# A change to a kernel

A Trainium2 kernel in raw Bass. Each change is traced through the code before it is run; then its result is given, and at the end why.

## The inputs

From the reference program:

~~~python
kernel_name = 'mk_metaformer_d2_conv_nhwc96_3df3f2'
~~~

The reference program's inputs, by name, type and shape:

~~~text
x: float32 [32, 56, 56, 96]
L0_conv_w_f: float32 [96, 195]
L0_conv_b_f: float32 [195]
L0_conv_w_ft: float32 [96, 99]
L0_conv_b_ft: float32 [99]
L0_conv_k_sp0: float32 [3, 3, 1, 96]
L0_conv_k_sp1: float32 [5, 5, 1, 96]
L0_conv_k_t0: float32 [3, 1, 96]
L0_conv_k_t1: float32 [5, 1, 96]
L0_conv_w_h: float32 [96, 96]
L0_conv_b_h: float32 [96]
L0_conv_w_ht: float32 [96, 96]
L0_conv_b_ht: float32 [96]
L0_conv_w_proj: float32 [96, 96]
L0_conv_b_proj: float32 [96]
L0_ffn_W1: float32 [384, 96]
L0_ffn_b1: float32 [384]
L0_ffn_W2: float32 [96, 384]
L0_ffn_b2: float32 [96]
L1_conv_kernel: float32 [5, 5, 96]
L1_conv_alpha: float32 [1, 1]
L1_conv_bias: float32 [1, 1]
L1_ffn_W1: float32 [384, 96]
L1_ffn_b1: float32 [384]
L1_ffn_W2: float32 [96, 384]
L1_ffn_b2: float32 [96]
~~~

## The kernel

This version passes the check below. Parts that the changes do not touch are left out, as marked.

~~~python
from contextlib import ExitStack
import concourse.bass as bass
from concourse import mybir
ALU = mybir.AluOpType
ACT = mybir.ActivationFunctionType
AX = mybir.AxisListType
F32 = mybir.dt.float32
F16 = mybir.dt.float16
FP8 = mybir.dt.float8e5
C = 96
T = 8
VIDEOS = 4
W = 56
ROW_PAIRS = W // 2
POS = 2 * W
TOK = T * POS
HALF = TOK // 2
TP = 128
TPOS = TP // T
TT = POS // TPOS
CG = C + 3
HID = 4 * C
HB = HID // 128
TPITCH = 160
TROW = TPITCH + TP
TSTRIP = TP - 1 + TROW
DEEP = 4
KC = 3 * POS
STRIP = KC + POS - 1
EDGES = {0: 0, 1: 1, W - 2: 3, W - 1: 4}
INNER = 2
GROUP = 16
STRIPS = 5
EPS_C, EPS_T = 1e-6, 1e-5
START = 1
def after(eng, sm, value):
    if value > 0:
        eng.wait_ge(sm, START + value)
def channels(eng, count, lead, body, unroll=4):
    def straight(k):
        body(k, k % unroll, lambda s: 0 <= k + s < count)
    first = (count - lead) % unroll
    for k in range(-lead, first):
        straight(k)
    with eng.Fori(0, (count - lead) // unroll) as turn:
        for i in range(unroll):
            body(unroll * turn + (first + i), (first + i) % unroll, lambda s: True)
    for k in range(count - lead, count):
        straight(k)
def metaformer(nc, x, w_f, b_f, w_ft, b_ft, k_sp0, k_sp1, k_t0, k_t1, w_h, b_h, w_ht, b_ht,
               w_proj, b_proj, ffn, l1_kernel, l1_alpha, l1_bias, identity, frame_mean, out):
    q_dram = nc.dram_tensor("q_scratch", (VIDEOS * ROW_PAIRS, C, TOK), F32).ap()
    strip_t = nc.dram_tensor("strip_t", (C, TSTRIP), F32).ap()
    strip_s = nc.dram_tensor("strip_s", (C, 3, STRIPS, STRIP), F32).ap()
    band_t = nc.dram_tensor("band_t", (C, TP, TROW), F32).ap()
    band_s = [nc.dram_tensor(f"band_s{i}", (C, W, KC + W), F32).ap() for i in range(2)]
    band_s += [nc.dram_tensor("band_s2", (C, POS, KC), F32).ap()]
# ... lines 58 to 60 left out
    def place(name, shape, dt):
        size = {F32: 4, F16: 2, FP8: 1}[dt]
        for d in shape[1:]:
            size *= d
        t = nc.alloc_sbuf_tensor_at(name, shape, dt, offset=cursor[0])
        cursor[0] += size + (-size) % 32
        return t
    spat = place("spat", [POS, T, ROW_PAIRS, CG], F32)
    second = place("second", [TP, T * ROW_PAIRS * C], F32)
    temp = second[:, 0:TT * ROW_PAIRS * CG].rearrange("p (k c) -> p k c", c=CG)
    xn1 = second[0:POS, :].rearrange("p (k t c) -> p t k c", t=T, c=C)
# ... lines 72 to 75 left out
    wproj = place("wproj", [C + 1, C], F32)
    ident = place("ident", [TP, TP], F32)
    ident8 = place("ident8", [POS, POS], FP8)
    tmean = place("tmean", [TP, TP], F32)
    cols = place("cols", [POS, 6], F32)
    ones, alpha, gate_bias, gate_bias1, eps_c, eps_t = (cols[:, i:i + 1] for i in range(6))
# ... lines 82 to 114 left out
    cursor[0] = phase_base
    b_wt = place("b_wt", [TP, DEEP, TROW], F32)
    b_w0 = place("b_w0", [POS, DEEP, KC], F32)
    b_w1 = place("b_w1", [POS, DEEP, KC], F32)
    NT, NS = TT * ROW_PAIRS, T * ROW_PAIRS
    g1t = place("g1t", [TP, 2, NT], F32)
    g2t = place("g2t", [TP, 2, NT], F32)
    p1t = place("p1t", [TP, 2, NT], F32)
    p2t = place("p2t", [TP, NT], F32)
    acct = place("acct", [TP, 2, NT], F32)
    g1s = place("g1s", [POS, 2, T, ROW_PAIRS], F32)
    p1s = place("p1s", [POS, 2, T, ROW_PAIRS], F32)
    b_tx = place("b_tx", [TP, 2, NT], F32)
    b_sx = place("b_sx", [POS, DEEP, T, ROW_PAIRS], F32)
    tgate2 = place("tgate2", [TP, NT], F32)
    sgate = b_sx[:, 2:4]
    g_x = b_sx
# ... lines 132 to 146 left out
    with ExitStack() as ctx:
        def sem(name):
            return ctx.enter_context(nc.semaphore(name))
        ps = ctx.enter_context(nc.psum_tensor("ps", [128, 8, 512], F32))
        frames = lambda bank: ps[0:POS, bank, 0:NS].rearrange("p (t k) -> p t k", t=T)
        g2s = [frames(3), frames(5)]
        g3t = [ps[:, 4, 0:NT], ps[:, 6, 0:NT]]
# ... lines 154 to 156 left out
        F_TR, F_Y, X, Y, Z = 3, 4, 5, 6, 7
# ... lines 158 to 164 left out
            def __init__(self, p, slot=0):
                self.slot = slot
                self.stats = sem(p + "_stats")
                self.sd = sem(p + "_sd")
                self.centred = sem(p + "_centred")
                self.rstd = sem(p + "_rstd")
                self.normed = sem(p + "_normed")
# ... lines 172 to 193 left out
        c_trs, c_trt, c_sT_ready, c_tT_ready = sem("c_trs"), sem("c_trt"), sem("c_sT_ready"), sem("c_tT_ready")
        c_ms, c_mt, c_qm_done, c_prod_done, c_proj, c_out = (sem(n) for n in ("c_mod_s", "c_mod_t", "c_q_mod_s", "c_product", "c_projected", "c_out"))
        c_ones = sem("c_ones_rows")
        class Ffn:
            def __init__(self, p):
                self.tr = sem(p + "_transposed")
                self.xT = sem(p + "_xT_ready")
                self.h_mm = sem(p + "_hidden_mm")
                self.h16 = sem(p + "_hidden_fp16")
                self.relu = sem(p + "_relu")
                self.h8 = [sem(p + f"_hidden_fp8_{h}") for h in range(2)]
                self.y_mm = sem(p + "_y_mm")
                self.y16 = sem(p + "_y_fp16")
                self.yb = sem(p + "_y_biased")
                self.out = sem(p + "_out")
# ... lines 209 to 213 left out
        N_CONST = 4
        R = ROW_PAIRS
        def wait_all(eng, *pairs):
            for sm, val in pairs:
                eng.wait_ge(sm, START + val)
        def after_rows1(eng, v):
            wait_all(eng, *((sm, 2 * R * v + 2 * R) for sm in (a_q_out, a_s_out, a_t_out)),
                     *((a_q_stored[u], 16 * (R // 2) * (v + 1)) for u in range(2)))
            if v > 0:
                wait_all(eng, (sF[1].out, 2 * R * v), *((f_stored[u], 16 * (R // 2) * v) for u in range(2)))
        def after_B(eng, v):
            wait_all(eng, (b_outs, C * v + C), (b_outt, C * v + C), (b_sum, C * v + C))
        def after_rows2(eng, v):
            wait_all(eng, (c_out, 2 * R * v + 2 * R), (sF[0].out, 2 * R * v + 2 * R), (nD.normed, R * v + R))
        def after_G(eng, v):
            wait_all(eng, (g_out, C * v + C))
        def norm_stats(dve, s, n, src):
            after(dve, s.normed, n - 1)
            for i in range(T // 2):
                op = nc.vector.bn_stats(stats[:, s.slot + n % 2, i, :], src[:, 2 * i:2 * i + 2, :].rearrange("p t c -> p c t"))
            op.then_inc(s.stats, 1)
        moment = lambda i, m: stats[:, i, :, :].rearrange("p i (g m) -> p (i g) m", m=3)[:, :, m]
        wide = lambda a: a.unsqueeze(2).to_broadcast([POS, T, C])
        def norm_sd(act, s, n, eps):
            i = s.slot + n % 2
            after(act, s.stats, n + 1)
            nc.scalar.activation(st_rstd[:, i, :], moment(i, 2), ACT.Sqrt, bias=eps[:], scale=1.0 / C).then_inc(s.sd, 1)
        def norm_rstd(dve, s, n):
            i = s.slot + n % 2
            after(dve, s.sd, n + 1)
            nc.vector.reciprocal(st_rstd[:, i, :], st_rstd[:, i, :]).then_inc(s.rstd, 1)
        def norm_centre(pool, s, n, src, dst):
            after(pool, s.stats, n + 1)
            nc.gpsimd.tensor_tensor(dst, src, wide(moment(s.slot + n % 2, 1)), ALU.subtract).then_inc(s.centred, 1)
        def norm_scale(pool, s, n, src, dst, **cast):
            after(pool, s.rstd, n + 1)
            nc.gpsimd.tensor_tensor(dst, src, wide(st_rstd[:, s.slot + n % 2, :]), ALU.mult, **cast).then_inc(s.normed, 1)
# ... lines 251 to 253 left out
        T_HALF = ((0, 4), (4, TT))
        def turns1(v, lead, tail, turn):
            def f(op, r, *h):
                if v > 0 and 0 <= r < R:
                    op(1, R * (v - 1) + r, *h)
            def a(op, r, *h):
                if v < VIDEOS and 0 <= r < R:
                    op(R * v + r, *h)
            for k in range(-lead, R + tail):
                turn(k, f, a)
        def turns2(v, lead, tail, turn):
            def f(op, r, *h):
                if 0 <= r < R:
                    op(0, R * v + r, *h)
            def c(op, r, *h):
                if 0 <= r < R:
                    op(R * v + r, *h)
            for k in range(-lead, R + tail):
                turn(k, f, c)
        def start(eng, *sems):
            for sm in sems:
                eng.sem_inc(sm, START)
        block = ctx.enter_context(nc.Block())
        @block.sync
        def _(sp):
            start(sp, *a_x_in, *a_q_stored, *b_wt_in, *b_w0_in, *b_w1_in, *c_q_in, *c_x_in, *g_w_in, *f_stored)
            row = lambda b: b.rearrange("(o n) -> o n", o=1)
            with nc.allow_non_contiguous_dma(reason="taps and biases across partitions, once"):
# ... lines 282 to 287 left out
                for t, w, b in ((wf, w_f, b_f), (wft, w_ft, b_ft), (wht, w_ht, b_ht), (wproj, w_proj, b_proj)):
                    sp.dma_start(t[0:C, :], w).then_inc(s_load, 16)
                    sp.dma_start(t[C:C + 1, :], row(b)).then_inc(s_load, 16)
                sp.dma_start(ident[:], identity).then_inc(s_load, 16)
                sp.dma_start(tmean[:], frame_mean).then_inc(s_load, 16)
                for l in range(2):
                    w1, b1, w2, b2 = ffn[l]
                    sp.dma_start(p_w1[l][:], w1.rearrange("(m p) c -> p m c", p=128)).then_inc(s_load, 16)
                    sp.dma_start(p_w2[l][:], w2).then_inc(s_load, 16)
                    sp.dma_start(p_b1[l][:], b1.rearrange("(m p) -> p m", p=128)).then_inc(s_load, 16)
                    sp.dma_start(p_b2[l][:], row(b2).to_broadcast([POS, C])).then_inc(s_load, 16)
                sp.dma_start(alpha[:], l1_alpha.to_broadcast([POS, 1])).then_inc(s_load, 16)
                sp.dma_start(gate_bias[:], l1_bias.to_broadcast([POS, 1])).then_inc(s_load, 16)
                sp.wait_ge(s_zero, 1)
                sp.dma_start(wh[CG:CG + 1, :], row(b_h)).then_inc(s_load, 16)
# ... lines 303 to 307 left out
            def band_t_part(q, part):
                n = TP // 4
                src = bass.AP(tensor=strip_t.tensor, offset=GROUP * q * TSTRIP + TP - 1 - n * part,
                              ap=[[TSTRIP, GROUP], [-1, n], [1, TROW]])
                sp.dma_start(band_t[GROUP * q:GROUP * q + GROUP, n * part:n * part + n, :], src).then_inc(s_band[q], 16)
            def band_s_part(i, done, lo, n, r):
                for w, count, strip in [(w, 1, EDGES[w]) for w in EDGES] + [(2, W - 4, INNER)]:
                    src = bass.AP(tensor=strip_s.tensor, offset=((3 * lo + i) * STRIPS + strip) * STRIP + POS - 1 - W * r - w,
                                  ap=[[3 * STRIPS * STRIP, n], [-1, count], [1, KC]])
                    sp.dma_start(band_s[i][lo:lo + n, W * r + w:W * r + w + count, :], src).then_inc(done, 16)
            def band_half_part(i, q, side):
                lo, mid = GROUP * q, W // 2
                edges = [(w, 1, EDGES[w]) for w in EDGES if w // mid == side]
                for w, count, strip in edges + [(max(2, mid * side), mid - 2, INNER)]:
                    src = bass.AP(tensor=strip_s.tensor, offset=((3 * lo + i) * STRIPS + strip) * STRIP + W - 1 - w,
                                  ap=[[3 * STRIPS * STRIP, GROUP], [-1, count], [1, KC + W]])
                    sp.dma_start(band_s[i][lo:lo + GROUP, w:w + count, :], src).then_inc(s_band[q], 16)
            def band_part(part):
                q, i, side = part // 4, part // 2 % 2, part % 2
                band_t_part(q, part % 4)
                band_half_part(i, q, side)
            def load_s(dst, i, k, done):
                for r in range(2):
                    at = W * (1 - r)
                    sp.dma_start(dst[W * r:W * (r + 1)], band_s[i][k, :, at:at + KC]).then_inc(done, 16)
            def load_x(n):
                after(sp, a_tr, 2 * (n - 3) + 2)
                sp.dma_start(a_slot(n), x_rows[n // R, n % R]).then_inc(a_x_in[n % 3], 16)
            def store_q(n):
                after(sp, a_q_out, 2 * n + 2)
                sp.dma_start(q_dram[n], a_q[:, n % 2, :]).then_inc(a_q_stored[n % 2], 16)
            def store_out(l, n):
                after(sp, sF[l].out, 2 * n + 2)
                sp.dma_start(out_rows[n // R, n % R], x_row(n)).then_inc(f_stored[n % 2], 16)
            def load_q(n):
                after(sp, c_qm_done, 2 * (n - 2) + 2)
                sp.dma_start(c_q[:, n % 2, :], q_dram[n]).then_inc(c_q_in[n % 2], 16)
            def load_res(n, h):
                after(sp, c_out, 2 * (n - 1) + h + 1)
                sp.dma_start(c_x[:, 4 * h:4 * h + 4], x_rows[n // R, n % R, :, 4 * h:4 * h + 4]).then_inc(c_x_in[h], 16)
            def rows1(v):
                if v > 0:
                    after_G(sp, v - 1)
                def turn(k, f, a):
                    a(load_x, k + 1)
                    f(store_out, k - 2)
                    a(store_q, k - 2)
                def turn_first(k, f, a):
                    a(load_x, k + 1)
                    a(store_q, k - 2)
                    if 0 <= k + 2 < 24:
                        band_part(k + 2)
                def turn_last(k, f, a):
                    f(store_out, k)
                turns1(v, 8, 8, turn_first if v == 0 else turn_last if v == VIDEOS else turn)
            def video(v, first):
                rows1(v)
                after_rows1(sp, v)
                if first:
                    for q in range(C // GROUP):
                        sp.wait_ge(s_band[q], 16 * 16)
                def phase_b(k, j, live):
                    n = C * v + k
                    if live(4):
                        if live(0):
                            sp.wait_ge(b_s1, START + n + 1)
                        load_s(b_w0[:, j, :], 0, k + 4, b_w0_in[j])
                        if live(0):
                            sp.wait_ge(b_t2, START + n + 1)
                            sp.wait_ge(b_s2, START + n + 1)
                        sp.dma_start(b_wt[:, j], band_t[k + 4]).then_inc(b_wt_in[j], 16)
                        load_s(b_w1[:, j, :], 1, k + 4, b_w1_in[j])
                channels(sp, C, 4, phase_b)
                after_B(sp, v)
                wait_all(sp, (c_rows, 2 * v + 2))
                def turn(k, f, c):
                    c(load_q, k + 1)
                    c(load_res, k, 0)
                    c(load_res, k, 1)
                    if first and 0 <= k - 2 < 12:
                        band_s_part(2, s_band1, GROUP * ((k - 2) // 2), GROUP, k % 2)
                turns2(v, 8, 8, turn)
                after_rows2(sp, v)
                sp.wait_ge(s_band1, 16 * 60)
                def phase_g(k, j, live):
                    if live(4):
                        if live(0):
                            sp.wait_ge(g_mm, START + C * v + k + 1)
                        sp.dma_start(b_w0[:, j, :], band_s[2][k + 4]).then_inc(g_w_in[j], 16)
                channels(sp, C, 4, phase_g)
            video(0, True)
            for v in range(1, VIDEOS):
                video(v, False)
            rows1(VIDEOS)
            for u in range(2):
                sp.wait_ge(f_stored[u], START + 16 * (R // 2) * VIDEOS)
        @block.tensor
        def _(pe):
            start(pe, a_tr, a_q_mm, a_s_mm, a_t_mm, b_t1, b_s1, b_t2, b_s2, b_tm, c_means, c_rows, c_trs, c_trt, c_ms, c_mt, c_proj, g_mm,
                  *(sm for s in sF for sm in (s.tr, s.h_mm, s.y_mm)))
            pe.wait_ge(s_load, 16 * 22)
            for l in range(2):
                for m in range(HB):
                    nc.tensor.transpose(ps[0:C, 2 * l, 128 * m:128 * m + 128], p_w1[l][:, m, :], ident[:]).then_inc(s_wT, 1)
                    nc.tensor.transpose(ps[:, 2 * l + 1, C * m:C * m + C], p_w2[l][:, 128 * m:128 * m + 128], ident[0:C, 0:C]).then_inc(s_wT, 1)
            pe.wait_ge(s_id, 2)
            for i, w in enumerate((wf, wft)):
                nc.tensor.matmul(ps[0:C, 4 + i, 0:w.shape[1]], p_centre[:], w[0:C, :], start=True, stop=True).then_inc(s_cw, 1)
            pe.wait_ge(s_quant, 4)
            pe.wait_ge(s_const, N_CONST)
            def tr_f(l, n, h):
                if h == 0:
                    after(pe, nF[l].normed, n + 1)
                after(pe, sF[l].xT, 2 * n + h)
                for j in range(4):
                    mm = nc.tensor.matmul(ps[0:C, F_TR, POS * j:POS * j + POS], f_x8[:, 4 * h + j, :], ident8[:], start=True, stop=True)
                mm.then_inc(sF[l].tr, 1)
            def hid(l, n, h):
                after(pe, sF[l].xT, 2 * n + h + 1)
                after(pe, sF[l].h16, 2 * n + h)
                for m in range(HB):
                    mm = nc.tensor.matmul(ps[:, m, 0:HALF], w1q[l][:, 128 * m:128 * m + 128], f_xT[:, half(h)], start=True, stop=True)
                mm.then_inc(sF[l].h_mm, 1)
            def y(l, n, h):
                after(pe, sF[l].h8[h], n + 1)
                after(pe, sF[l].y16, 2 * n + h)
                for j in range(4):
                    for m in range(HB):
                        mm = nc.tensor.matmul(ps[0:POS, F_Y, C * j:C * j + C], f_h8[:, h, m, POS * j:POS * j + POS], w2q[l][:, m, :],
                                              start=(m == 0), stop=(m == HB - 1))
                mm.then_inc(sF[l].y_mm, 1)
            def tr_a(n, h):
                if h == 0:
                    after(pe, nA.normed, n + 1)
                    after(pe, a_q_out, 2 * n)
                else:
                    after(pe, a_xT_ready, 2 * n + 1)
                for j in range(4):
                    mm = nc.tensor.transpose(ps[0:C, Z, POS * j:POS * j + POS], a_slot(n)[:, 4 * h + j, :], ident[0:POS, 0:POS])
                mm.then_inc(a_tr, 1)
            def q(n, h):
                after(pe, a_xT_ready, 2 * n + 2)
                after(pe, a_q_out, 2 * n + h)
                nc.tensor.matmul(ps[0:C, Z, 0:HALF], wf[:, 0:C], a_xT[:, half(h)], start=True, stop=True).then_inc(a_q_mm, 1)
            def s_ctx(n, h):
                after(pe, a_xT_ready, 2 * n + h + 1)
                after(pe, a_t_out, 2 * n + h - 1)
                for j in range(4):
                    at = HALF * h + POS * j
                    mm = nc.tensor.matmul(ps[0:POS, X + h, CG * j:CG * j + CG], a_xT[:, at:at + POS], wf[:, C:2 * C + 3], start=True, stop=True)
                mm.then_inc(a_s_mm, 1)
            def t_ctx(n, h):
                after(pe, a_xB_ready, n + 1)
                after(pe, a_s_out, 2 * n + h + 1)
                lo, hi = T_HALF[h]
                for b in range(lo, hi):
                    mm = nc.tensor.matmul(ps[:, X + h, CG * (b - lo):CG * (b - lo) + CG], a_xB[:, TP * b:TP * b + TP], wft[:, :], start=True, stop=True)
                mm.then_inc(a_t_mm, 1)
            def tr_s(n, h):
                if h == 0:
                    after(pe, c_tT_ready, 2 * n)
                else:
                    after(pe, c_sT_ready, 2 * n + 1)
                for j in range(4):
                    mm = nc.tensor.transpose(ps[0:CG, Z, POS * j:POS * j + POS], spat[:, 4 * h + j, n % R, :], ident[0:POS, 0:POS])
                mm.then_inc(c_trs, 1)
            def tr_t(n, h):
                if h == 0:
                    after(pe, c_sT_ready, 2 * n + 2)
                else:
                    after(pe, c_tT_ready, 2 * n + 1)
                lo, hi = T_HALF[h]
                for b in range(lo, hi):
                    mm = nc.tensor.transpose(ps[0:C, Z, TP * (b - lo):TP * (b - lo) + TP], temp[:, TT * (n % R) + b, 0:C], ident[:])
                mm.then_inc(c_trt, 1)
            def mean_rows(v):
                after(pe, c_g3, v + 1)
                for t in range(T):
                    mm = nc.tensor.matmul(ps[0:CG + 1, t // 4, C * (t % 4):C * (t % 4) + C], g3_cols[:, t, :], wh[0:C, :], start=True, stop=True)
                    if t % 4 == 3:
                        mm.then_inc(c_rows, 1)
                after(pe, c_wh_ready, 2 * v + 2)
            def mod_s(n, h):
                if n % R == 0 and h == 0:
                    mean_rows(n // R)
                after(pe, c_sT_ready, 2 * n + h + 1)
                if h == 0:
                    after(pe, c_out, 2 * n - 1)
                else:
                    after(pe, c_qm_done, 2 * n + 1)
                for t in range(4 * h, 4 * h + 4):
                    mm = nc.tensor.matmul(ps[0:C, X, POS * (t % 4):POS * (t % 4) + POS], c_wh[:, t, :], c_sT[:, POS * t:POS * t + POS], start=True, stop=True)
                mm.then_inc(c_ms, 1)
            def mod_t(n, h):
                after(pe, c_tT_ready, 2 * n + 2)
                if h == 0:
                    after(pe, c_out, 2 * n)
                else:
                    after(pe, c_prod_done, 2 * n + 1)
                nc.tensor.matmul(ps[0:C, Y, 0:HALF], wht[:], c_tT[:, half(h)], start=True, stop=True).then_inc(c_mt, 1)
            def proj(n, h):
                after(pe, c_prod_done, 2 * n + 2)
                for j in range(4):
                    at = HALF * h + POS * j
                    mm = nc.tensor.matmul(ps[0:POS, X + h, C * j:C * j + C], c_prod[:, at:at + POS], wproj[:], start=True, stop=True)
                mm.then_inc(c_proj, 1)
            def warm(count):
                for _ in range(count):
                    nc.tensor.matmul(ps[:, F_TR, 0:4 * TP], tmean[:], ident[:].unsqueeze(1).to_broadcast([TP, 4, TP]), start=True, stop=True)
            def rows1(v):
                if v > 0:
                    after_G(pe, v - 1)
                if v < VIDEOS:
                    after(pe, a_ones, 2 * v + 2)
                def turn(k, f, a):
                    f(y, k, 0)
                    a(s_ctx, k - 1, 0)
                    a(tr_a, k, 0)
                    a(s_ctx, k - 1, 1)
                    f(hid, k + 1, 1)
                    f(tr_f, k + 2, 1)
                    f(y, k, 1)
                    a(tr_a, k, 1)
                    a(t_ctx, k - 1, 0)
                    a(q, k, 0)
                    a(t_ctx, k - 1, 1)
                    f(hid, k + 2, 0)
                    a(q, k, 1)
                    f(tr_f, k + 3, 0)
                def turn_first(k, f, a):
                    if 3 <= k < R:
                        warm(12 if k == 3 else 2)
                    a(t_ctx, k - 2, 0)
                    a(tr_a, k - 1, 1)
                    a(t_ctx, k - 2, 1)
                    a(q, k - 1, 0)
                    a(s_ctx, k - 1, 0)
                    a(q, k - 1, 1)
                    a(s_ctx, k - 1, 1)
                    a(tr_a, k, 0)
                def turn_last(k, f, a):
                    f(y, k - 2, 0)
                    f(hid, k, 0)
                    f(tr_f, k + 1, 0)
                    f(y, k - 2, 1)
                    f(hid, k, 1)
                    f(tr_f, k + 1, 1)
                turns1(v, 8, 8, turn_first if v == 0 else turn_last if v == VIDEOS else turn)
            def rows2(v):
                def turn(k, f, c):
                    f(hid, k - 5, 0)
                    c(tr_s, k - 2, 1)
                    f(tr_f, k - 5, 1)
                    c(proj, k - 3, 0)
                    c(tr_t, k - 2, 0)
                    c(proj, k - 3, 1)
                    f(y, k - 6, 0)
                    c(tr_t, k - 2, 1)
                    c(mod_s, k - 2, 0)
                    f(hid, k - 5, 1)
                    c(mod_t, k - 2, 0)
                    f(tr_f, k - 4, 0)
                    c(tr_s, k - 1, 0)
                    f(y, k - 6, 1)
                    c(mod_s, k - 2, 1)
                    c(mod_t, k - 2, 1)
                turns2(v, 8, 8, turn)
            for v in range(VIDEOS):
                rows1(v)
                after_rows1(pe, v)
                def band(bank, w, rhs):
                    o = ps[0:POS, bank, 0:NS].rearrange("p (t k) -> p t k", t=T)
                    for i, off in enumerate((0, -1, 1)):
                        lo, hi = max(0, -off), R - max(0, off)
                        mm = nc.tensor.matmul(o[:, :, lo:hi], w[:, POS * (1 - off):POS * (2 - off)], rhs(lo + off, hi + off),
                                              start=(i == 0), stop=(i == 2))
                    return mm
                def phase_b(k, j, live):
                    n = C * v + k
                    if live(3):
                        b, w = (j + 3) % DEEP, (j + 1) % 2
                        pe.wait_ge(b_wt_in[b], START + 4 * C * v + 4 * (k + 3 - b) + 16)
                        pe.wait_ge(b_tx_in, START + n + 4)
                        pe.wait_ge(b_g1t, START + n + 3)
                        nc.tensor.matmul(ps[:, 0, 0:NT], b_wt[:, b, 0:TP], b_tx[:, w, :],
                                         start=True, stop=True).then_inc(b_t1, 1)
                        pe.wait_ge(b_w0_in[b], START + 8 * C * v + 8 * (k + 3 - b) + 32)
                        pe.wait_ge(b_sx_in, START + n + 4)
                        pe.wait_ge(b_g1s, START + n + 3)
                        band(1, b_w0[:, b], lambda lo, hi: b_sx[:, w, :, lo:hi]).then_inc(b_s1, 1)
                    if live(2):
                        b, u = (j + 2) % DEEP, j % 2
                        pe.wait_ge(b_g1t, START + n + 3)
                        pe.wait_ge(b_g2t, START + n + 2)
                        nc.tensor.matmul(ps[:, 2, 0:NT], b_wt[:, b, TPITCH:TROW], g1t[:, u, :], start=True, stop=True).then_inc(b_t2, 1)
                        pe.wait_ge(b_w1_in[b], START + 8 * C * v + 8 * (k + 2 - b) + 32)
                        pe.wait_ge(b_g1s, START + n + 3)
                        if live(0):
                            pe.wait_ge(b_p2s, START + n + 1)
                            pe.wait_ge(b_sum, START + n + 1)
                        band(3 + 2 * u, b_w1[:, b], lambda lo, hi: g1s[:, u, :, lo:hi]).then_inc(b_s2, 1)
                    if live(1):
                        w = (j + 1) % 2
                        pe.wait_ge(b_g2t, START + n + 2)
                        pe.wait_ge(b_p3t, START + n)
                        nc.tensor.matmul(g3t[w], tmean[:], g2t[:, w, :], start=True, stop=True).then_inc(b_tm, 1)
                channels(pe, C, 3, phase_b)
                after_B(pe, v)
                for t in range(T):
                    mm = nc.tensor.matmul(ps[0:C, F_TR, t:t + 1], sums[:, :, t], ones[:, 0:1], start=True, stop=True)
                mm.then_inc(c_means, 1)
                after(pe, c_ones, 3 * v + 3)
                rows2(v)
                after_rows2(pe, v)
                def phase_g(k, j, live):
                    n = C * v + k
                    if live(2):
                        b = (j + 2) % DEEP
                        pe.wait_ge(g_w_in[b], START + 4 * C * v + 4 * (k + 2 - b) + 16)
                        pe.wait_ge(g_x_in, START + n + 3)
                        if live(-2):
                            pe.wait_ge(g_mul, START + n - 1)
                        band(b, b_w0[:, b], lambda lo, hi: g_x[:, b, :, lo:hi]).then_inc(g_mm, 1)
                channels(pe, C, 2, phase_g)
            rows1(VIDEOS)
        @block.scalar
        def _(act):
            start(act, a_q_out, a_xT_ready, a_xB_ready, b_g1t, b_g1s, b_g2t, b_g2s, b_g3t, b_tx_in, b_sx_in, b_gates, c_g3, c_sT_ready, c_tT_ready, g_gate,
                  *(s.sd for s in (nA, nD, *nF)), *(sm for s in sF for sm in (s.xT, s.h16, s.y16, s.h8[0])), sF[0].h8[1])
            act.wait_ge(s_wT, 12)
            for l in range(2):
                nc.scalar.activation(w1q[l][:], ps[0:C, 2 * l, 0:HID], ACT.Copy, saturate=False).then_inc(s_quant, 1)
                nc.scalar.activation(w2q[l][:], ps[:, 2 * l + 1, 0:HB * C].rearrange("p (m c) -> p m c", m=HB), ACT.Copy, saturate=False).then_inc(s_quant, 1)
            act.wait_ge(s_bias1, 1)
            def sd_f(l, n):
                norm_sd(act, nF[l], n, eps_t)
            def sd_d(n):
                norm_sd(act, nD, n, eps_c)
            def sd_a(n):
                norm_sd(act, nA, n, eps_c)
            def xT_f(l, n, h):
                after(act, sF[l].tr, 2 * n + h + 1)
                after(act, sF[l].h_mm, 2 * n + h - 1)
                nc.scalar.activation(f_xT[:, half(h)], ps[0:C, F_TR, 0:HALF], ACT.Copy, saturate=False).then_inc(sF[l].xT, 1)
            def h16(l, n, h):
                after(act, sF[l].h_mm, 2 * n + h + 1)
                after(act, sF[l].h8[h], n)
                nc.scalar.activation(f_h16[:, h], ps[:, 0:HB, 0:HALF], ACT.Copy).then_inc(sF[l].h16, 1)
            def h8(l, n, h):
                after(act, sF[l].relu, 2 * n + h + 1)
                after(act, sF[l].y_mm, 2 * n + h - 1)
                nc.scalar.activation(f_h8[:, h], f_h16[:, h], ACT.Copy, saturate=False).then_inc(sF[l].h8[h], 1)
            def y16(l, n, h):
                after(act, sF[l].y_mm, 2 * n + h + 1)
                after(act, sF[l].out, 2 * n + h - 1)
                nc.scalar.activation(f_y[:, h], ps[0:POS, F_Y, 0:4 * C].rearrange("p (t c) -> p t c", t=4), ACT.Copy).then_inc(sF[l].y16, 1)
            def xT_a(n, h):
                after(act, a_tr, 2 * n + h + 1)
                after(act, a_q_mm, 2 * n + h - 1)
                after(act, a_s_mm, 2 * n + h - 1)
                after(act, a_xB_ready, n)
                nc.scalar.activation(a_xT[0:C, half(h)], ps[0:C, Z, 0:HALF], ACT.Copy).then_inc(a_xT_ready, 1)
            def xB_a(n):
                after(act, a_xT_ready, 2 * n + 2)
                after(act, a_t_mm, 2 * n)
                nc.scalar.activation(a_xB[0:C, :].rearrange("c (b t j) -> c t b j", t=T, j=TPOS),
                                     a_xT[0:C, :].rearrange("c (t b j) -> c t b j", t=T, j=TPOS), ACT.Copy).then_inc(a_xB_ready, 1)
            def q_out(n, h):
                after(act, a_q_mm, 2 * n + h + 1)
                if h == 0:
                    after(act, a_q_stored[n % 2], 16 * (n // 2))
                nc.scalar.activation(a_q[:, n % 2, half(h)], ps[0:C, Z, 0:HALF], ACT.Copy).then_inc(a_q_out, 1)
            def sT_c(n, h):
                after(act, c_trs, 2 * n + h + 1)
                after(act, c_ms, 2 * n + h - 1)
                nc.scalar.activation(c_sT[0:CG, half(h)], ps[0:CG, Z, 0:HALF], ACT.Copy).then_inc(c_sT_ready, 1)
            def tT_c(n, h):
                after(act, c_trt, 2 * n + h + 1)
                after(act, c_mt, 2 * n)
                lo, hi = T_HALF[h]
                nc.scalar.activation(c_tT[0:C, :].rearrange("p (t b j) -> p b t j", t=T, b=TT)[:, lo:hi],
                                     ps[0:C, Z, 0:TP * (hi - lo)].rearrange("p (b t j) -> p b t j", t=T, j=TPOS), ACT.Copy).then_inc(c_tT_ready, 1)
            def rows1(v):
                if v > 0:
                    after_G(act, v - 1)
                if v < VIDEOS:
                    after(act, a_ones, 2 * v + 2)
                def turn(k, f, a):
                    a(xT_a, k - 1, 1)
                    f(y16, k - 1, 1)
                    f(h8, k, 0)
                    a(q_out, k - 1, 0)
                    a(sd_a, k + 1)
                    f(xT_f, k + 1, 1)
                    f(h16, k + 1, 0)
                    a(q_out, k - 1, 1)
                    a(xB_a, k - 1)
                    f(xT_f, k + 2, 0)
                    f(sd_f, k + 4)
                    f(y16, k, 0)
                    a(xT_a, k, 0)
                    f(h16, k + 1, 1)
                def turn_first(k, f, a):
                    a(q_out, k - 1, 1)
                    a(xT_a, k, 0)
                    a(sd_a, k + 1)
                    a(xT_a, k, 1)
                    a(q_out, k, 0)
                    a(xB_a, k)
                def turn_last(k, f, a):
                    f(h8, k + 2, 0)
                    f(sd_f, k + 5)
                    f(h16, k + 3, 0)
                    f(xT_f, k + 4, 0)
                    f(y16, k + 1, 1)
                    f(xT_f, k + 4, 1)
                    f(h16, k + 3, 1)
                    f(y16, k + 2, 0)
                turns1(v, 8, 8, turn_first if v == 0 else turn_last if v == VIDEOS else turn)
            def rows2(v):
                def turn(k, f, c):
                    f(xT_f, k - 2, 1)
                    f(sd_f, k - 1)
                    c(tT_c, k + 1, 0)
                    f(h16, k - 2, 0)
                    c(tT_c, k + 1, 1)
                    f(h8, k - 3, 1)
                    f(y16, k - 3, 0)
                    f(h16, k - 2, 1)
                    f(xT_f, k - 1, 0)
                    f(y16, k - 3, 1)
                    c(sT_c, k + 2, 0)
                    f(h8, k - 2, 0)
                    c(sT_c, k + 2, 1)
                    c(sd_d, k - 5)
                turns2(v, 8, 8, turn)
            for v in range(VIDEOS):
                rows1(v)
                after_rows1(act, v)
                nc.scalar.activation(sgate.rearrange("p g t k -> p g (t k)"), spat[:, :, :, C:C + 2].rearrange("p t k g -> p g (t k)"),
                                     ACT.Copy).then_inc(b_gates, 1)
                nc.scalar.activation(tgate, temp[:, :, C:C + 2].rearrange("p k g -> p g k"), ACT.Copy).then_inc(b_gates, 1)
                nc.scalar.activation(tgate2[:], temp[:, :, C + 2:C + 3].rearrange("p k g -> p (g k)"), ACT.Copy).then_inc(b_gates, 1)
                def phase_b(k, j, live):
                    n = C * v + k
                    u, w = j % 2, (j + 1) % 2
                    if live(4):
                        at = bass.ds(k + 4, 1)
                        if live(2):
                            act.wait_ge(b_t1, START + n + 3)
                        nc.scalar.activation(b_tx[:, u, :], temp[:, :, at].rearrange("p k o -> p (k o)"), ACT.Copy).then_inc(b_tx_in, 1)
                        if live(2):
                            act.wait_ge(b_s1, START + n + 3)
                        nc.scalar.activation(b_sx[:, u], spat[:, :, :, at].rearrange("p t k o -> p t (k o)"), ACT.Copy).then_inc(b_sx_in, 1)
                    if live(3):
                        act.wait_ge(b_t1, START + n + 4)
                        if live(1):
                            act.wait_ge(b_p1t, START + n + 2)
                            act.wait_ge(b_t2, START + n + 2)
                        nc.scalar.activation(g1t[:, w, :], ps[:, 0, 0:NT], ACT.Gelu).then_inc(b_g1t, 1)
                        act.wait_ge(b_s1, START + n + 4)
                        if live(1):
                            act.wait_ge(b_p1s, START + n + 2)
                            act.wait_ge(b_s2, START + n + 2)
                        nc.scalar.activation(g1s[:, w], frames(1), ACT.Gelu).then_inc(b_g1s, 1)
                    if live(2):
                        act.wait_ge(b_t2, START + n + 3)
                        if live(0):
                            act.wait_ge(b_p2t, START + n + 1)
                            act.wait_ge(b_tm, START + n + 1)
                        nc.scalar.activation(g2t[:, u, :], ps[:, 2, 0:NT], ACT.Gelu).then_inc(b_g2t, 1)
                        act.wait_ge(b_s2, START + n + 3)
                        nc.scalar.activation(g2s[u], g2s[u], ACT.Gelu).then_inc(b_g2s, 1)
                    if live(1):
                        act.wait_ge(b_tm, START + n + 2)
                        nc.scalar.activation(g3t[w], g3t[w], ACT.Gelu).then_inc(b_g3t, 1)
                channels(act, C, 4, phase_b)
                after_B(act, v)
                wait_all(act, (c_means, v + 1), (b_cols, v + 1))
                nc.scalar.activation(g3_cols[:, :, CG - 1], ps[0:C, F_TR, 0:T], ACT.Gelu, scale=1.0 / (W * W)).then_inc(c_g3, 1)
                wait_all(act, (c_ones, 3 * v + 3))
                rows2(v)
                after_rows2(act, v)
                def phase_g(k, j, live):
                    n = C * v + k
                    b = (j + 2) % DEEP
                    if live(2):
                        act.wait_ge(g_mm, START + n + 3)
                        nc.scalar.activation(conv_gate[b], conv_gate[b], ACT.Identity,
                                             scale=alpha[:], bias=gate_bias1[:]).then_inc(g_gate, 1)
                channels(act, C, 2, phase_g)
            rows1(VIDEOS)
        @block.vector
        def _(dve):
            start(dve, a_s_out, a_t_out, b_sum, b_p1s, b_p2s, b_outs, b_p3t, b_outt, c_wh_ready, c_qm_done, c_prod_done, c_out, g_mul, g_out,
                  *(sm for s in (nA, nD, *nF) for sm in (s.stats, s.rstd)),
                  *(sm for s in sF for sm in (s.relu, s.yb, s.out)), sF[1].h8[1])
            dve.wait_ge(s_taps_in, 16 * 15)
            dve.wait_ge(s_zero, 3)
            for i, taps in enumerate(p_taps_t):
                n_k = taps.shape[1]
                for b in range(n_k):
                    at = TPITCH * i + TP - 1 - TPOS * (b - n_k // 2)
                    nc.vector.tensor_copy(p_strip_t[:, at:at + 1], taps[:, b:b + 1]).then_inc(s_tap, 1)
            for i, taps in enumerate(p_taps_s):
                n_k = taps.shape[1]
                for a in range(n_k):
                    for b in range(n_k):
                        d = b - n_k // 2
                        lo, hi = max(0, d), STRIPS - max(0, -d)
                        at = 2 * POS - 1 - W * (a - n_k // 2) - d
                        nc.vector.tensor_copy(p_strip_s[:, i, lo:hi, at:at + 1], taps[:, a, b:b + 1].unsqueeze(1).to_broadcast([C, hi - lo, 1])).then_inc(s_tap, 1)
            dve.wait_ge(s_load, 16 * 22)
            nc.vector.tensor_copy(ident8[:], ident[0:POS, 0:POS], saturate=False).then_inc(s_id, 1)
            nc.vector.tensor_scalar(p_centre[:], ident[0:C, 0:C], 1.0 / C, None, ALU.subtract).then_inc(s_id, 1)
            for i, w in enumerate((wf, wft)):
                dve.wait_ge(s_cw, i + 1)
# ... lines 825 to 835 left out
            def bn_f(l, n):
                if l == 0:
                    after(dve, c_out, 2 * n + 2)
                norm_stats(dve, nF[l], n, x_row(n))
            def rstd_f(l, n):
                norm_rstd(dve, nF[l], n)
            def bn_d(n):
                after(dve, sF[0].out, 2 * n + 2)
                norm_stats(dve, nD, n, x_row(n))
            def rstd_d(n):
                norm_rstd(dve, nD, n)
            def bn_a(n):
                after(dve, a_x_in[n % 3], 16 * (n // 3) + 16)
                norm_stats(dve, nA, n, a_slot(n))
            def rstd_a(n):
                norm_rstd(dve, nA, n)
            def relu(l, n, h):
                after(dve, sF[l].h16, 2 * n + h + 1)
                for m in range(HB):
                    op = nc.vector.tensor_scalar(f_h16[:, h, m, :], f_h16[:, h, m, :], b1q[l][:, m:m + 1], 0.0, ALU.add, ALU.max)
                op.then_inc(sF[l].relu, 1)
            def h8(l, n, h):
                after(dve, sF[l].relu, 2 * n + h + 1)
                after(dve, sF[l].y_mm, 2 * n + h - 1)
                nc.vector.tensor_copy(f_h8[:, h], f_h16[:, h], saturate=False).then_inc(sF[l].h8[h], 1)
            def yb(l, n, h):
                after(dve, sF[l].y16, 2 * n + h + 1)
                nc.vector.tensor_tensor(f_y[:, h], f_y[:, h], b2q[l][:].unsqueeze(1).to_broadcast([POS, 4, C]), ALU.add).then_inc(sF[l].yb, 1)
            def res(l, n, h):
                after(dve, sF[l].yb, 2 * n + h + 1)
                nc.vector.tensor_tensor(x_half(n, h), x_half(n, h), f_y[:, h], ALU.add).then_inc(sF[l].out, 1)
            def s_out(n, h):
                after(dve, a_s_mm, 2 * n + h + 1)
                if n >= R:
                    m = n - R
                    after(dve, f_stored[m % 2], 16 * (m // 2 + 1))
                nc.vector.tensor_copy(spat[:, 4 * h:4 * h + 4, n % R, :],
                                      ps[0:POS, X + h, 0:4 * CG].rearrange("p (t c) -> p t c", t=4)).then_inc(a_s_out, 1)
            def t_out(n, h):
                lo, hi = T_HALF[h]
                after(dve, a_t_mm, 2 * n + h + 1)
                nc.vector.tensor_copy(temp[:, TT * (n % R) + lo:TT * (n % R) + hi, :],
                                      ps[:, X + h, 0:CG * (hi - lo)].rearrange("p (b c) -> p b c", c=CG)).then_inc(a_t_out, 1)
            def q_mod(n, h):
                after(dve, c_ms, 2 * n + h + 1)
                after(dve, c_q_in[n % 2], 16 * (n // 2 + 1))
                after(dve, c_proj, 2 * n + h - 1)
                nc.vector.tensor_tensor(c_prod[0:C, half(h)], ps[0:C, X, 0:HALF], c_q[:, n % 2, half(h)], ALU.mult).then_inc(c_qm_done, 1)
            def prod(n, h):
                after(dve, c_mt, 2 * n + h + 1)
                after(dve, c_qm_done, 2 * n + h + 1)
                nc.vector.tensor_tensor(c_prod[0:C, half(h)], ps[0:C, Y, 0:HALF], c_prod[0:C, half(h)], ALU.mult).then_inc(c_prod_done, 1)
            def c_res(n, h):
                after(dve, c_proj, 2 * n + h + 1)
                after(dve, c_x_in[h], 16 * (n + 1))
                nc.vector.tensor_tensor(x_half(n, h), ps[0:POS, X + h, 0:4 * C].rearrange("p (t c) -> p t c", t=4),
                                        c_x[:, 4 * h:4 * h + 4], ALU.add).then_inc(c_out, 1)
            def rows1(v):
                if v > 0:
                    after_G(dve, v - 1)
                def turn(k, f, a):
                    f(res, k - 1, 0)
                    a(s_out, k - 2, 0)
                    a(bn_a, k + 1)
                    a(s_out, k - 2, 1)
                    f(rstd_f, k + 3)
                    a(t_out, k - 2, 0)
                    f(yb, k - 1, 1)
                    f(relu, k, 1)
                    f(res, k - 1, 1)
                    f(bn_f, k + 4)
                    a(t_out, k - 2, 1)
                    f(h8, k, 1)
                    f(relu, k + 1, 0)
                    f(yb, k, 0)
                    a(rstd_a, k + 1)
                def turn_first(k, f, a):
                    a(t_out, k - 3, 0)
                    a(bn_a, k)
                    a(t_out, k - 3, 1)
                    a(s_out, k - 2, 0)
                    a(s_out, k - 2, 1)
                    a(rstd_a, k)
                def turn_last(k, f, a):
                    f(res, k, 0)
                    f(bn_f, k + 5)
                    f(res, k, 1)
                    f(relu, k + 2, 1)
                    f(rstd_f, k + 5)
                    f(yb, k + 1, 0)
                    f(h8, k + 2, 1)
                    f(relu, k + 3, 0)
                    f(yb, k + 1, 1)
                turns1(v, 8, 8, turn_first if v == 0 else turn_last if v == VIDEOS else turn)
            def rows2(v):
                def turn(k, f, c):
                    f(res, k - 5, 1)
                    f(relu, k - 3, 0)
                    c(q_mod, k, 0)
                    c(prod, k, 0)
                    c(bn_d, k - 6)
                    c(q_mod, k, 1)
                    c(prod, k, 1)
                    f(yb, k - 4, 0)
                    f(relu, k - 3, 1)
                    f(res, k - 4, 0)
                    c(c_res, k, 0)
                    f(rstd_f, k - 1)
                    f(yb, k - 4, 1)
                    c(c_res, k, 1)
                    c(rstd_d, k - 6)
                    f(bn_f, k)
                turns2(v, 8, 8, turn)
            dve.wait_ge(s_strip, 32)
            for v in range(VIDEOS):
# ... lines 951 to 980 left out
                for h in range(2):
                    wait_all(dve, (c_rows, 2 * v + h + 1))
                    nc.vector.tensor_tensor(c_wh[:, 4 * h:4 * h + 4, :], ps[0:CG + 1, h, 0:4 * C].rearrange("p (t c) -> p t c", t=4),
                                            wh[:].unsqueeze(1).to_broadcast([CG + 1, 4, C]), ALU.add).then_inc(c_wh_ready, 1)
                rows2(v)
                after_rows2(dve, v)
                def phase_g(k, j, live):
                    n = C * v + k
                    u, b = j % 2, (j + 1) % DEEP
                    if live(1):
                        dve.wait_ge(g_gate, START + n + 2)
                        if live(0):
                            dve.wait_ge(g_out, START + n)
                        nc.vector.tensor_tensor(gated[1 - u], conv_gate[b], g_x[:, b], ALU.mult).then_inc(g_mul, 1)
                    if live(0):
                        x_k = spat[:, :, :, bass.ds(k, 1)].rearrange("p t k o -> p t (k o)")
                        dve.wait_ge(g_mul, START + n + 1)
                        nc.vector.tensor_tensor(x_k, gated[u], x_k, ALU.add).then_inc(g_out, 1)
# ... lines 999 to 1016 left out
            def centre_f(l, n):
                after(pool, nF[l].normed, n)
                norm_centre(pool, nF[l], n, x_row(n), f_xn[:])
            def scale_f(l, n):
                after(pool, nF[l].centred, n + 1)
                after(pool, sF[l].tr, 2 * n)
                norm_scale(pool, nF[l], n, f_xn[:], f_x8[:], saturate=False)
            def scale_a(n):
                norm_scale(pool, nA, n, a_slot(n), a_slot(n))
            def scale_d(n):
                r, i = n % R, nD.slot + n % 2
                after(pool, nD.rstd, n + 1)
                nc.gpsimd.tensor_tensor(d_mr[:, :, r], moment(i, 1), st_rstd[:, i, :], ALU.mult).then_inc(nD.centred, 1)
                after(pool, c_trt, 2 * (n - r + min(R - 1, (T * C * (r + 1) - 1) // (TT * CG))) + 2)
                if T * C * (r + 1) > spare:
                    after(pool, c_qm_done, 2 * (n - r) + 2 * R)
                after(pool, nD.centred, n + 1)
                norm_scale(pool, nD, n, x_row(n), xn1[:, :, r, :])
            def rows1(v):
                if v > 0:
                    after_G(pool, v - 1)
                if v < VIDEOS:
                    for row in (a_xT[C:C + 1, :], a_xB[C:C + 1, :]):
                        nc.gpsimd.memset(row, 1.0).then_inc(a_ones, 1)
                    after(pool, a_ones, 2 * v + 2)
                def turn(k, f, a):
                    a(scale_a, k)
                    f(centre_f, k + 3)
                    f(scale_f, k + 3)
                def turn_first(k, f, a):
                    a(scale_a, k - 6)
                def turn_last(k, f, a):
                    f(centre_f, k + 3)
                    f(scale_f, k + 3)
                turns1(v, 8, 8, turn_first if v == 0 else turn_last if v == VIDEOS else turn)
            def rows2(v):
                def turn(k, f, c):
                    c(scale_d, k - 6)
                    f(scale_f, k)
                    f(centre_f, k + 1)
                turns2(v, 8, 8, turn)
# ... lines 1058 to 1089 left out
                def phase_g(k, j, live):
                    n = C * v + k
                    if live(3):
                        if live(-1):
                            pool.wait_ge(g_mul, START + n)
                        nc.gpsimd.tensor_tensor(g_x[:, (j + 3) % DEEP], xn1[:, :, :, bass.ds(k + 3, 1)].rearrange("p t k o -> p t (k o)"), d_mr[:], ALU.subtract).then_inc(g_x_in, 1)
                channels(pool, C, 3, phase_g)
            rows1(VIDEOS)
_INS = ["x", "L0_conv_w_f", "L0_conv_b_f", "L0_conv_w_ft", "L0_conv_b_ft", "L0_conv_k_sp0", "L0_conv_k_sp1", "L0_conv_k_t0",
# ... lines 1099 to 1101 left out
def kernel(**inputs):
# ... lines 1103 to 1108 left out
    def given(name, array):
        array = _np.ascontiguousarray(array)
        arrays[f"in_{name}_dram"] = array
        a[name] = nc.dram_tensor(f"in_{name}_dram", array.shape, _mybir.dt.from_np(array.dtype), kind="ExternalInput").ap()
    for name in _INS:
        given(name, inputs[name])
    given("identity", _np.eye(TP, dtype=_np.float32))
    given("frame_mean", _np.kron(_np.full((T, T), 1.0 / T, _np.float32), _np.eye(TPOS, dtype=_np.float32)))
    out = nc.dram_tensor("out_0_dram", (VIDEOS * T, W, W, C), F32, kind="ExternalOutput").ap()
# ... lines 1118 to 1122 left out
~~~

## The check

Each version is built for the chip and then run in the instruction-level simulator with its race detector on. The run must end, and the outputs must be finite and agree with the reference within bounds. A version can fail by a data race, a semaphore race, a deadlock, NaN or inf, wrong values, a read of memory that it has not written, or a refusal by the build. The simulator fills memory that was never written with NaN and refuses most reads of bytes that still belong to an earlier tile.

## Change 1, to the kernel above

~~~diff
--- before.py
+++ after.py
@@ -511,9 +511,9 @@
                     at = HALF * h + POS * j
                     mm = nc.tensor.matmul(ps[0:POS, X + h, C * j:C * j + C], c_prod[:, at:at + POS], wproj[:], start=True, stop=True)
                 mm.then_inc(c_proj, 1)
-            def warm(count):
+            def warm(count, bank=F_TR):
                 for _ in range(count):
-                    nc.tensor.matmul(ps[:, F_TR, 0:4 * TP], tmean[:], ident[:].unsqueeze(1).to_broadcast([TP, 4, TP]), start=True, stop=True)
+                    nc.tensor.matmul(ps[:, bank, 0:4 * TP], tmean[:], ident[:].unsqueeze(1).to_broadcast([TP, 4, TP]), start=True, stop=True)
             def rows1(v):
                 if v > 0:
                     after_G(pe, v - 1)
@@ -555,6 +555,8 @@
                 turns1(v, 8, 8, turn_first if v == 0 else turn_last if v == VIDEOS else turn)
             def rows2(v):
                 def turn(k, f, c):
+                    if R + 3 <= k < R + 6:
+                        warm(4, Y)
                     f(hid, k - 5, 0)
                     c(tr_s, k - 2, 1)
                     f(tr_f, k - 5, 1)
@@ -616,6 +618,7 @@
                 for t in range(T):
                     mm = nc.tensor.matmul(ps[0:C, F_TR, t:t + 1], sums[:, :, t], ones[:, 0:1], start=True, stop=True)
                 mm.then_inc(c_means, 1)
+                warm(8, Y)
                 after(pe, c_ones, 3 * v + 3)
                 rows2(v)
                 after_rows2(pe, v)
~~~

### Trace

1. The diff, hunk by hunk.
 - `warm(count, bank=F_TR)`: the destination bank becomes a parameter. The matmul writes 128 partitions and columns 0:512 of that bank, and reads `tmean` and `ident`. It has no semaphore.
 - `rows2.turn`: `if R + 3 <= k < R + 6: warm(4, Y)`. With R = 28 this is k = 31, 32, 33. Four writes of bank 6 are issued at the head of each turn.
 - After `c_means`: `warm(8, Y)`, eight writes of bank 6 before `after(pe, c_ones, 3 * v + 3)`.

2. Legality. The operands and shape are those of the old `warm`: 4 × 128 = 512 fp32 columns, one bank, start and stop both set. `turn_first` still gets bank 3 by default. `tmean` and `ident` were loaded before `pe.wait_ge(s_load, 16 * 22)` and are constants. No new space is taken and no counter moves.

3. `warm(8, Y)` after the means. Does anyone still use bank 6? In phase B, `g3t[1]` is `ps[:, 6, 0:NT]`: written by the tensor engine under `b_tm`, rewritten in place by ScalarE under `b_g3t`, then consumed by VectorE, which owns `b_p3t`. Before the warm-up stands `after_B(pe, v)`, waiting for `b_outs`, `b_outt` and `b_sum` at C*v + C, which is 96 for v = 0. The bodies that increment `b_p3t` and `b_outt` are in the omitted vector code, so whether the last `b_outt` follows the last read is not printed. The later `mod_t(0, 0)` also writes bank 6; at v = 0 its `c_out` wait is empty, leaving the `after_B` waits and the `c_tT_ready` chain. The printed lines give no fault here.

4. After those eight, the next bank-6 write is `mod_t`, on the same queue with start=True. The Trainium skill's TensorE page says matmuls start and complete in program order. `prod` reads only after `c_mt`, so it sees the `mod_t` result. The `mean_rows` banks are 0 and 1, and `F_TR` is 3; neither is overwritten.

5. Turns 31 to 33: who used bank 6 last? `proj(n, h)` writes `X + h`, so h = 1 is bank 6. It is called as `c(proj, k - 3, 1)`. A middle turn, k = 15, issues `proj(12, 1)`; the following `mod_t(13, 0)` waits for `c_out` 2 * 13 = 26, which closes the read by `c_res(12, 1)`. In the tail, k = 30 issues `proj(27, 1)`, the final row. Its reader is `c_res(27, 1)`, which reads `ps[0:POS, X + h, ...]`, waits for `c_proj` 56 and raises `c_out` to 56. No `mod_t` follows.

6. Does any wait after `proj(27, 1)` still reach `c_res(27, 1)`? The tensor queue then has, for v = 0:
 - `y(24, 0)`: `h8[0]` 25 and `y16` 48. These need ReLU of row 24 and `out` 46.
 - `hid(25, 1)`: `xT` 52 and `h16` 51. `h16(25, 0)` needs `h8[0]` 25, hence ReLU of row 24 only.
 - `tr_f(26, 0)`: `normed` 27, hence `rstd_f(26)` and `bn_f(26)`, whose wait is `c_out` 54, one row short.
 - `y(24, 1)`: `h8[1]` 25, hence `relu(24, 1)`; `y16` 49, whose `y16(24, 0)` needs `out` 47, from `res(23, 0)`.

7. Position of those on the vector queue. DVE turn 27 runs `relu(24, 0)`, ..., `relu(24, 1)`, `res(23, 0)`, `c_res(27, 0)`, `rstd_f(26)`, `yb(23, 1)`, `c_res(27, 1)`. Every vector result from step 6 sits before `c_res(27, 1)`. The pool chain ends at `scale_f(26)`, and ScalarE's work up to `y16(24, 0)` needs nothing later. The possible indirect edge is therefore absent.

8. At k = 31 `warm(4, Y)` comes first, ahead of `hid(26, 0)`. It writes bank 6, partitions 0–127, while `c_res(27, 1)` may be reading partitions 0–111 of the same bank. Nothing orders the two. The skill's PSUM page makes any two engines on one bank × quadrant at once a collision. `c_res(27, 1)` also waits for `c_x_in[1]`, a DMA, so it can be late, and warm-up products could then reach the residual. The turns recur for each video.

9. End of `rows2`: `after_rows2(pe, v)` waits for `c_out` 2 * R * v + 56, but stands after the three warm-ups. It protects phase G, not them.

10. Weighing: the means warm-up shows no printed fault. The turn-31 warm-up has an unordered write against the read by `c_res(27, 1)`, already in video 0. Wrong values are a schedule-dependent consequence; the missing order exists on every schedule. The forecast is a reported data race on PSUM bank 6.

Verdict before the run: it fails with a data race (chance of passing: 5 in 100).

### Result

The version failed with a data race.

~~~text
PsumBankConflict: PSUM bank conflict (core 0): PE WRITE(ps) and the earlier DVE READ(ps) both use PSUM bank 6, partitions 0-31, and nothing orders them: the earlier instruction is DVE instruction #1567 and engine PE is only synchronized with DVE instructions through #1565.
Prior Instruction I-37093 : DVE TensorTensor wait:S[c_x_in1]>=449 out=[dt.float32@spat_49_set+13761:[[22176, 112], [2772, 4], [1, 96]]] in=[dt.float32@ps_set+3072:[[4096, 112], [1, 384]], dt.float32@c_x_112_set+384:[[768, 112], [1, 384]]] op=AluOpType.add  update:S[c_out]++1
Current Instruction I-6495 :  PE Matmult out=[dt.float32@ps_set+3072:[[4096, 128], [1, 512]]] in=[dt.float32@ident_56_set:[[128, 128], [0, 4], [1, 128]], dt.float32@tmean_58_set:[[128, 128], [1, 128]]] start_tensor_calc=True stop_tensor_calc=True tile_size=(128, 128) tile_position=(0, 0) 
~~~

## Trying a fix

Step 8 found this. The earlier DVE read is `c_res(27, 1)`: `c_x_in1` >= 449 is START + 16 * 28. The PE write is `warm(4, Y)` at k = 31. Before it, `tensor` must wait for `c_out` at `2 * R * v + 2 * R`; one wait covers all three warm turns.

~~~diff
--- before.py
+++ after.py
@@ -557,4 +557,5 @@
                 def turn(k, f, c):
                     if R + 3 <= k < R + 6:
+                        after(pe, c_out, 2 * R * v + 2 * R)
                         warm(4, Y)
                     f(hid, k - 5, 0)
~~~

The last `c_res` of each video raises `c_out` to the awaited count, so all bank 6 reads precede the warm-ups. Deadlock is the new risk, but vector turn 27 needs tensor work only up to `proj(27, 1)` and `y(23, 1)`, issued by turn 30. The means warm-up already passed in video 0. Later videos repeat the same order, leaving little besides the left-out lines as risk. Chance of passing: 94 in 100.

The patched version passed the check.

The run confirms that the added wait removes the reported conflict without a deadlock, in the simulator and not on a chip. The patch cures the fault: the last `c_res` makes the awaited increment, and every warm-up stays. It gives up an overlap: the tensor queue is in order, so `hid(k - 5, 0)` at k = 31 and the work behind it now also wait for that residual.

## Why change 1 failed

The deciding rule is the Trainium skill's, on its PSUM page: accesses by two engines to one bank and quadrant must be kept apart by a semaphore. Before the change, no bank 6 write stood between the last `proj` and `after_rows2`, whose full `c_out` count protected everything behind it.

A chip would be exposed too: overlap raises `PSUM_COLLISION` and corrupts reads, and an earlier warm-up write would replace the projection before the residual add. Not run.

The trace in hindsight. The forecast was right. Step 8 decided it, resting on steps 5 to 7, and these hold. One statement in step 3 is false, without effect on the verdict: the waits before `mod_t(0, 0)` are not only those of `after_B` and the `c_tT_ready` chain. `mod_s(0, 0)`, earlier in the same turn, calls `mean_rows(0)`, which waits for `c_g3` 1 and for `c_wh_ready` 2, and VectorE raises the latter. Those waits stand after the means warm-up, so they do not guard it. Step 3 otherwise rested on left-out vector code; the patched version keeps `warm(8, Y)` at that place with no added wait and passed, so the simulator has no objection to that placement. Wrong values, named in steps 8 and 10 as a possible consequence, were not seen: the failing run stopped at the conflict, and the patched version orders that write after the read.

To carry over. When filler matmuls are added to the tail of a software pipeline, find the last access by another engine, read or write, to their PSUM bank in the quadrants that they write, and check that a wait before them reaches it; the guard that the steady turns get from the next row's matmul is gone once rows run out.
